# A change to a kernel

A Trainium2 kernel in raw Bass for eight cores. Each change is traced through the code before it is run; then its result is given, and at the end why.

## The inputs

From the reference program:

~~~python
kernel_name = 'mk_metaformer_d1_conv_nchw512_r2_3c65c9'
~~~

The reference program's inputs, by name, type and shape, before any split over the cores:

~~~text
x: float32 [8, 256, 32, 32]
L0_conv_wq: float32 [256, 256]
L0_conv_bq: float32 [256]
L0_conv_wk: float32 [256, 256]
L0_conv_bk: float32 [256]
L0_conv_wv: float32 [256, 256]
L0_conv_bv: float32 [256]
L0_conv_wo: float32 [256, 256]
L0_conv_bo: float32 [256]
L0_ffn_W_gate: float32 [256, 8]
L0_ffn_b_gate: float32 [8]
L0_ffn_W_thr: float32 [256, 1]
L0_ffn_b_thr: float32 [1]
L0_ffn_W_exp: float32 [8, 256, 256]
L0_ffn_b_exp: float32 [8, 256]
~~~

## The kernel

This version passes the check below. Parts that the changes do not touch are left out, as marked.

~~~python
from contextlib import ExitStack
import concourse.bass as bass
import concourse.mybir as mybir
from concourse.alu_op_type import AluOpType as ALU
F32 = mybir.dt.float32
F32R = mybir.dt.float32r
ACT = mybir.ActivationFunctionType
AX = mybir.AxisListType
CORES = 8
P = 128
C, SIDE = 256, 32
L = SIDE * SIDE
K2 = C // P
TILES = L // P
PAIRS = TILES // 2
HEADS, HD = 8, 32
E = 8
EPS_ATT = 1e-6
EPS_LN1 = 1e-6
EPS_LN2 = 1e-5
THRESHOLD = 0.25
NO_WEIGHT = 1e-30
GC = 10
WC = GC + E * C
CM = C + 2
STACK = 96
ROWS = E + 1
ACCS = 5
EXPERT_BANKS = 3
WARM_UP = 4
B_COLS = 3 * C + E + 1
B_ROW = 96
GATE_OPS = 8
GROUPS = [slice(0, GC + 2 * C)] + [slice(GC + 2 * g * C, GC + 2 * (g + 1) * C) for g in (1, 2, 3)]
PIECES = [(0, 0), (1, 0), (0, 1), (1, 1), (0, 2), (1, 2), (0, 3), (1, 3)]
DVE_PIECES = (0, 1, 2, 3, 4, 5)
def need(engine, semaphore, count):
    if count > 0:
        engine.wait_ge(semaphore, count)
def real(t):
    return 0 <= t < TILES
def pair(p):
    return slice(2 * p, 2 * p + 2)
def half(i):
    return slice(i * P, (i + 1) * P)
def build(nc, x_cm, x_tm, wk, wq, wv, wo, b_rows, b_value, w_gated, b_exp, out):
    ctx = ExitStack()
    with ctx:
        def sb(name, shape, dt=F32):
            return ctx.enter_context(nc.sbuf_tensor(name, shape, dt))
        def bank(name):
            return ctx.enter_context(nc.psum_tensor(name, [P, 512], F32))
        def sem(name):
            return ctx.enter_context(nc.semaphore(name))
        def f32(ap):
            return ap.bitcast(F32)
# ... lines 57 to 107 left out
        x2 = sb("x2", [P, 4, C])
        square = sb("square", [P, C])
        power = sb("power", [P, 4])
        var2 = sb("var2", [P, 4])
        rstd2 = sb("rstd2", [P, 4])
        n2_hi = sb("n2_hi", [P, 2, K2, P], F32R)
        n2_lo = sb("n2_lo", [P, 2, K2, P], F32R)
        logit = sb("logit", [P, 2, E + 1])
        neg_max = sb("neg_max", [P, 2])
        thr_exp = sb("thr_exp", [P, 2])
        thr_den = sb("thr_den", [P, 2])
        thr_inv = sb("thr_inv", [P, 2])
        cut = sb("cut", [P, 2])
        w_top = sb("w_top", [P, 2])
        w_inv = sb("w_inv", [P, 2])
        w_scale = sb("w_scale", [P, 2, E])
        w_row = sb("w_row", [P, 4, ROWS])
        w_stack = sb("w_stack", [P, 2, STACK], F32R)
        w_turn = sb("w_turn", [STACK, 2, P], F32R)
        acc = sb("acc", [P, 2, C])
        acc_last = sb("acc_last", [P, 2, C])
        scaled = sb("scaled", [P, 2, 2, C])
        scaled7 = sb("scaled7", [P, 2, C])
        b_term = sb("b_term", [P, 2, C])
        pair_sum = sb("pair_sum", [P, C])
        bias_sum = sb("bias_sum", [P, C])
        triple = sb("triple", [P, C])
        y = sb("y", [P, TILES, C])
        banks = [bank(f"bank{i}") for i in range(8)]
        k_banks = q_banks = banks[0:4]
        expert_banks = banks[0:EXPERT_BANKS]
        p_be = banks[3]
        turn_banks = banks[4:6]
        p_o, p_tq = banks[4], banks[5]
        p_xk, p_kv = banks[6], banks[7]
        p_tn, p_g = banks[6], banks[7]
        p_bkq, p_bog = banks[6], banks[7]
        p_ksum = banks[6][:, C:2 * C]
        p_sixth = banks[6][:, 0:C]
        mix_banks = (p_o, p_kv)
        G_EXP = GC + C + 2
# ... lines 149 to 152 left out
        def expert_bank(t, n):
            return expert_banks[(4 * t + n) % EXPERT_BANKS]
        def expert_columns(t, e):
            return expert_bank(t, (e - 1) // 2)[:, (e - 1) % 2 * C:((e - 1) % 2 + 1) * C]
        ld_w = [sem("ld_wk"), sem("ld_wq")]
# ... lines 158 to 169 left out
        shift1_set, mean1_set, n1_set, x_res_set = sem("shift1_set"), sem("mean1_set"), sem("n1_set"), sem("x_res_set")
        k_projected, k_t_set, k_exp_set, k_set = sem("k_projected"), sem("k_t_set"), sem("k_exp_set"), sem("k_set")
        keys_added, k_acc_step, k_fold_set = sem("keys_added"), sem("k_acc_step"), sem("k_fold_set")
        ksum_done, k_sum_set, xk_set, kv_done = sem("ksum_done"), sem("k_sum_set"), sem("xk_set"), sem("kv_done")
        kv_set, mix_done, mix_set = sem("kv_set"), sem("mix_done"), sem("mix_set")
        q_projected, q_t_set, q_exp_set, q_set = sem("q_projected"), sem("q_t_set"), sem("q_exp_set"), sem("q_set")
        q_dot_dve, q_dot_gp, den_set, den_e_set, z_set = (
            sem("q_dot_dve"), sem("q_dot_gp"), sem("den_set"), sem("den_e_set"), sem("z_set"))
        qz_dve, qz_gp, q_turned, q_turn_set = sem("qz_dve"), sem("qz_gp"), sem("q_turned"), sem("q_turn_set")
        attended, x2_set, power_set, rstd2_step = sem("attended"), sem("x2_set"), sem("power_set"), sem("rstd2_step")
        n_turned, n2_hi_set, n2_lo_set = sem("n_turned"), sem("n2_hi_set"), sem("n2_lo_set")
        gated, gate_step, thr_exp_set, g_exp_set = sem("gated"), sem("gate_step"), sem("thr_exp_set"), sem("g_exp_set")
        w_scale_set, w_set = sem("w_scale_set"), sem("w_set")
        experts_done, acc_step = sem("experts_done"), sem("acc_step")
        scaled_set, scaled7_set, b_term_set = sem("scaled_set"), sem("scaled7_set"), sem("b_term_set")
        pair_set, bias_sum_set, triple_set, y_set = sem("pair_set"), sem("bias_sum_set"), sem("triple_set"), sem("y_set")
        w_stack_step, w_turned, w_turn_set, be_done = (
            sem("w_stack_step"), sem("w_turned"), sem("w_turn_set"), sem("be_done"))
        last_step, odd_set = sem("last_step"), sem("odd_set")
        CONSTS = 8 + P // HD
        def flat(ap):
            return ap.rearrange("p k l -> p (k l)")
        def heads(ap):
            return ap.rearrange("p t (h d) -> p (t h) d", h=HEADS)
        block = ctx.enter_context(nc.Block())
        @block.sync
        def _(sp):
            def load_image(p):
                sp.dma_start(x_in[:, p].rearrange("p k l -> p (k l)"), x_cm[p]).then_inc(cm_loaded[p], 16)
            def load_tokens(p):
                sp.dma_start(x_tok[:, pair(p)].rearrange("p t c -> p (t c)"), x_tm[p]).then_inc(tm_loaded[p], 16)
            def load_experts(g):
                at = GROUPS[g]
                width = at.stop - at.start
                sp.dma_start(we_raw[:, :, at], w_gated[:, 2 * at.start:2 * at.stop].rearrange("p (k c) -> p k c", c=width)
                             ).then_inc(ld_e[g], 16)
            def load_projection(n, m):
                sp.dma_start(wkq_t[:, n], m).then_inc(ld_w[n], 16)
            load_projection(0, wk)
            load_image(0)
            load_tokens(0)
            load_image(1)
            load_tokens(1)
            load_image(2)
            load_tokens(2)
            load_image(3)
            load_projection(1, wq)
            load_tokens(3)
            load_experts(0)
            sp.dma_start(wo_raw[:, :, :], wo).then_inc(ld_wo, 16)
            load_experts(1)
            sp.dma_start(wv_t[:, :, :], wv).then_inc(ld_wv, 16)
            sp.dma_start(be_raw[:, :], b_exp).then_inc(ld_be, 16)
            load_experts(2)
            load_experts(3)
            for t in range(TILES - 1):
                sp.wait_ge(y_set, t + 1)
                sp.dma_start(out[t], y[:, t]).then_inc(y_stored, 16)
            sp.wait_ge(last_step, 9)
            sp.dma_start(out[TILES - 1], y[:, TILES - 1]).then_inc(y_stored, 16)
            sp.wait_ge(y_stored, 16 * TILES)
        @block.gpsimd
        def _(gp):
            gp.memset(b_pad[0:B_ROW, :], 0.0).then_inc(pad_set, 1)
            gp.memset(ident[:, :], 0.0).then_inc(const_set, 1)
            gp.wait_ge(const_set, 1)
            gp.affine_select(out=ident[:, :], in_=ident[:, :], compare_op=ALU.not_equal, fill=1.0, base=0,
                             pattern=[[-1, P]], channel_multiplier=1).then_inc(const_set, 1)
            gp.memset(neg_one[:, :], -1.0).then_inc(const_set, 1)
            gp.memset(neg_half[:, :], -0.5).then_inc(const_set, 1)
            gp.memset(zeros[:, :], 0.0).then_inc(const_set, 1)
            gp.memset(wo_c[:, :, C:CM], 0.0).then_inc(const_set, 1)
            gp.memset(f32(w_stack[:, :, :]), 0.0).then_inc(const_set, 1)
            gp.memset(mask[:, :, :], 0.0).then_inc(const_set, 1)
            gp.wait_ge(const_set, 8)
            for h in range(P // HD):
                at = slice(h * HD, (h + 1) * HD)
                gp.memset(mask[at, :, at], 1.0).then_inc(const_set, 1)
            gp.wait_ge(const_set, CONSTS)
            def scale_input(p):
                gp.wait_ge(stats1_set, 2 * p + 2)
                gp.tensor_scalar(var1[:, pair(p)], stats1[:, pair(p), 1], EPS_LN1, 1.0, ALU.add, ALU.mult).then_inc(var1_set, 1)
                gp.wait_ge(var1_set, p + 1)
                gp.tensor_tensor(rstd1[:, pair(p)], var1[:, pair(p)], neg_half[:, 0:2], ALU.pow).then_inc(rstd1_set, 1)
                gp.wait_ge(rstd1_set, p + 1)
                for t in (2 * p, 2 * p + 1):
                    gp.tensor_scalar(shift1[:, t:t + 1], stats1[:, t, 0:1], rstd1[:, t:t + 1], -1.0,
                                     ALU.mult, ALU.mult).then_inc(shift1_set, 1)
            def add_up_keys(p):
                gp.wait_ge(k_set, p + 1)
                if p > 1:
                    gp.wait_ge(k_acc_step, p - 1)
                gp.tensor_tensor(k_acc[:, :], k_o[:, pair(0)] if p == 1 else k_acc[:, :], k_o[:, pair(p)],
                                 ALU.add).then_inc(k_acc_step, 1)
            def fold_keys():
                gp.wait_ge(k_acc_step, PAIRS - 1)
                gp.tensor_tensor(k_fold[:, :], k_acc[:, 0], k_acc[:, 1], ALU.add).then_inc(k_fold_set, 1)
            def add_bias(p):
                if p == 0:
                    gp.wait_ge(bias_set, 2)
                gp.wait_ge(tm_loaded[p], 16)
                gp.tensor_tensor(x_res[:, pair(p)], x_tok[:, pair(p)], b_o.unsqueeze(1).to_broadcast([P, 2, C]),
                                 ALU.add).then_inc(x_res_set, 1)
            def experts_low(n):
                k, cols = PIECES[n][0], GROUPS[PIECES[n][1]]
                gp.wait_ge(we_hi_set, n + 1)
                gp.tensor_tensor(we_lo[:, k, cols], we_raw[:, k, cols], f32(we_hi[:, k, cols]),
                                 ALU.subtract).then_inc(we_lo_gp, 1)
            def dot_queries(p):
                gp.wait_ge(k_sum_set, 1)
                gp.wait_ge(q_set, p + 1)
                need(gp, den_set, p - 1)
                gp.tensor_tensor(q_dot[:, p % 2], q_o[:, pair(p)], k_sum[:, :].unsqueeze(1).to_broadcast([P, 2, C]),
                                 ALU.mult).then_inc(q_dot_gp, 1)
            def scale_queries(p):
                gp.wait_ge(z_set, p + 1)
                need(gp, q_turned, p - 1)
                gp.tensor_tensor(heads(qz[:, p % 2]), heads(q_o[:, pair(p)]),
                                 z[:, pair(p)].rearrange("p t h -> p (t h)").unsqueeze(2).to_broadcast([P, 2 * HEADS, HD]),
                                 ALU.mult).then_inc(qz_gp, 1)
            def scale_tokens(t):
                i = t % 4
                gp.wait_ge(power_set, t + 1)
                need(gp, w_scale_set, t - 3)
                gp.tensor_scalar(var2[:, i:i + 1], power[:, i:i + 1], 1.0 / C, EPS_LN2, ALU.mult, ALU.add).then_inc(rstd2_step, 1)
                gp.wait_ge(rstd2_step, 2 * t + 1)
                gp.tensor_tensor(rstd2[:, i:i + 1], var2[:, i:i + 1], neg_half[:, 0:1], ALU.pow).then_inc(rstd2_step, 1)
            def stack_weights(t):
                i, row = t % 2, w_row[:, t % 4]
                gp.wait_ge(w_set, t + 1)
                need(gp, w_turned, t - 1)
                gp.tensor_copy(w_stack[:, i, 0:ROWS], row).then_inc(w_stack_step, 1)
                gp.tensor_copy(w_stack[:, i, 64:64 + ROWS], row).then_inc(w_stack_step, 1)
                gp.wait_ge(w_stack_step, 3 * t + 1)
                gp.tensor_tensor(w_stack[:, i, 32:32 + ROWS], row, f32(w_stack[:, i, 0:ROWS]),
                                 ALU.subtract).then_inc(w_stack_step, 1)
            def add_pair(t):
                gp.wait_ge(scaled_set, 2 * t + 2)
                need(gp, bias_sum_set, t)
                gp.tensor_tensor(pair_sum[:, :], scaled[:, t % 2, 0], scaled[:, t % 2, 1], ALU.add).then_inc(pair_set, 1)
            def add_seventh(t):
                gp.wait_ge(scaled7_set, t + 1)
                gp.wait_ge(pair_set, t + 1)
                need(gp, triple_set, t)
                gp.tensor_tensor(bias_sum[:, :], pair_sum[:, :], scaled7[:, t % 2], ALU.add).then_inc(bias_sum_set, 1)
            def add_biases(t):
                gp.wait_ge(b_term_set, t + 1)
                gp.wait_ge(bias_sum_set, t + 1)
                need(gp, y_set, t)
                gp.tensor_tensor(triple[:, :], bias_sum[:, :], b_term[:, t % 2], ALU.add).then_inc(triple_set, 1)
            def finish(t):
                gp.wait_ge(acc_step, ACCS * (t + 1))
                gp.wait_ge(triple_set, t + 1)
                gp.tensor_tensor(y[:, t], acc[:, t % 2], triple[:, :], ALU.add).then_inc(y_set, 1)
            def step(s):
                if s > 0:
                    if real(s + 1):
                        scale_tokens(s + 1)
                    add_seventh(s - 1)
                stack_weights(s)
                if s == 1:
                    scale_queries(2)
                    dot_queries(3)
                if s == 3:
                    scale_queries(3)
                if s > 0:
                    add_biases(s - 1)
                    finish(s - 1)
                if s in (1, 3):
                    add_bias((s + 3) // 2)
                if s < TILES - 1:
                    add_pair(s)
            scale_input(0)
            scale_input(1)
            scale_input(2)
            add_bias(0)
            scale_input(3)
            add_up_keys(1)
            add_up_keys(2)
            add_up_keys(3)
            fold_keys()
            gp.wait_ge(qz_dve, 1)
            experts_low(6)
            dot_queries(1)
            experts_low(7)
            scale_tokens(0)
            scale_queries(1)
            scale_tokens(1)
            add_bias(1)
            dot_queries(2)
            for s in range(TILES):
                step(s)
        @block.scalar
        def _(act):
            act.dma_start(b_pad[B_ROW:B_ROW + 1, :], b_rows).then_inc(ld_b, 16)
            act.dma_start(b_v[:, :], b_value).then_inc(ld_bv, 16)
            def projection_biases():
                act.wait_ge(bias_spread, 1)
                act.activation(b_kq1[:, :], p_bkq[:, :], ACT.Identity, bias=1.0).then_inc(bias_set, 1)
            def other_biases():
                act.wait_ge(bias_spread, 2)
                act.activation(b_og[:, :], p_bog[:, 0:C + E + 1], ACT.Copy).then_inc(bias_set, 1)
            def output_weights():
                act.wait_ge(ld_wo, 16)
                act.wait_ge(const_set, CONSTS)
                for k in range(K2):
                    act.activation(wo_c[:, k, 0:C], wo_raw[:, k], ACT.Copy, scale=-1.0 / C,
                                   accum_out=wo_c[:, k, C:C + 1]).then_inc(wo_mean, 1)
                for k in range(K2):
                    act.wait_ge(wo_mean, k + 1)
                    act.activation(wo_c[:, k, 0:C], wo_raw[:, k], ACT.Identity, bias=wo_c[:, k, C:C + 1]).then_inc(wo_set, 1)
            def output_bias():
                act.wait_ge(bias_set, 2)
                act.activation(bo_copy[:, :], b_o, ACT.Copy, scale=1.0 / C, accum_out=bo_mean[:, :]).then_inc(bo_mean_set, 1)
            def biases_high():
                act.wait_ge(ld_be, 16)
                act.activation(be_top[:, :], be_raw[:, :], ACT.Copy).then_inc(be_hi_set, 1)
                act.activation(be[0:64, :], be_raw[0:64, :], ACT.Copy).then_inc(be_hi_set, 1)
            def experts_high(n):
                k, g = PIECES[n]
                act.wait_ge(ld_e[g], 16)
                act.activation(we_hi[:, k, GROUPS[g]], we_raw[:, k, GROUPS[g]], ACT.Copy).then_inc(we_hi_set, 1)
            def normalise(p):
                act.wait_ge(shift1_set, 2 * p + 2)
                for t in (2 * p, 2 * p + 1):
                    act.activation(n1[:, t], x_tok[:, t], ACT.Identity, bias=shift1[:, t:t + 1],
                                   scale=rstd1[:, t:t + 1]).then_inc(n1_set, 1)
            def keys_exp(p):
                if p == 0:
                    act.wait_ge(const_set, CONSTS)
                act.wait_ge(k_t_set, 2 * p + 2)
                act.activation(flat(k_e[:, pair(p)]), k_banks[p][:, :], ACT.Exp, bias=neg_one[:, :]).then_inc(k_exp_set, 1)
            def queries_exp(p):
                act.wait_ge(q_t_set, 2 * p + 2)
                act.activation(flat(q_e[:, pair(p)]), q_banks[p][:, :], ACT.Exp,
                               bias=neg_one[:, :]).then_inc(q_exp_set, 1)
            def key_sums_out():
                act.wait_ge(ksum_done, 1)
                act.activation(k_sum[:, :], p_ksum, ACT.Copy).then_inc(k_sum_set, 1)
            def products_out():
                act.wait_ge(keys_added, PAIRS)
                act.activation(xk[:, :], p_xk[:, :], ACT.Copy).then_inc(xk_set, 1)
            def mix_out():
                for d in range(K2):
                    act.wait_ge(mix_done, d + 1)
                    act.activation(mix[:, d], mix_banks[d][:, 0:CM], ACT.Copy).then_inc(mix_set, 1)
            def queries_out(p):
                act.wait_ge(q_turned, p + 1)
                need(act, attended, 2 * (p - 1))
                act.activation(q_turn[:, p % 2].rearrange("p t k l -> p (t k l)"), p_tq[:, :], ACT.Copy).then_inc(q_turn_set, 1)
            def token_power(t):
                i = t % 4
                act.wait_ge(x2_set, 2 * t + 1)
                need(act, rstd2_step, 2 * (t - 4) + 1)
                act.activation(square[:, :], x2[:, i], ACT.Square, accum_out=power[:, i:i + 1]).then_inc(power_set, 1)
            def tokens_high(t):
                act.wait_ge(n_turned, t + 1)
                need(act, experts_done, 4 * (t - 1))
                act.activation(flat(n2_hi[:, t % 2]), p_tn[:, 0:C], ACT.Copy).then_inc(n2_hi_set, 1)
            def gate_exp(t):
                i = t % 2
                act.wait_ge(gate_step, GATE_OPS * t + 1)
                act.activation(thr_exp[:, i:i + 1], logit[:, i, E:E + 1], ACT.Exp, scale=-1.0).then_inc(thr_exp_set, 1)
                act.wait_ge(gate_step, GATE_OPS * t + 2)
                act.activation(g_exp, logit[:, i, 0:E], ACT.Exp, bias=neg_max[:, i:i + 1],
                               accum_out=g_sum).then_inc(g_exp_set, 1)
            def scale_pair(t):
                i = t % 2
                act.wait_ge(experts_done, 4 * t + 2)
                act.wait_ge(w_scale_set, t + 1)
                need(act, pair_set, t - 1)
                act.activation(scaled[:, i, 0], expert_columns(t, 3), ACT.Copy, scale=w_scale[:, i, 3:4]).then_inc(scaled_set, 1)
                act.activation(scaled[:, i, 1], expert_columns(t, 4), ACT.Copy, scale=w_scale[:, i, 4:5]).then_inc(scaled_set, 1)
            def scale_seventh(t):
                i = t % 2
                act.wait_ge(experts_done, 4 * t + 4)
                need(act, bias_sum_set, t - 1)
                act.activation(scaled7[:, i], expert_columns(t, 7), ACT.Copy, scale=w_scale[:, i, 7:8]).then_inc(scaled7_set, 1)
            def start_odd_chain():
                t = TILES - 1
                act.wait_ge(w_scale_set, t + 1)
                act.wait_ge(experts_done, 4 * t + 1)
                act.activation(acc_last[:, 1], expert_columns(t, 1), ACT.Copy, scale=w_scale[:, t % 2, 1:2]).then_inc(odd_set, 1)
            def weights_out(t):
                act.wait_ge(w_turned, t + 1)
                need(act, be_done, t - 1)
                to_turn = p_tq if t == TILES - 1 else p_be
                act.activation(w_turn[:, t % 2], to_turn[0:STACK, 0:P], ACT.Copy).then_inc(w_turn_set, 1)
            def bias_out(t):
                act.wait_ge(be_done, t + 1)
                need(act, triple_set, t - 1)
                act.activation(b_term[:, t % 2], p_be[:, 0:C], ACT.Copy).then_inc(b_term_set, 1)
            def step(s):
                if s == TILES - 1:
                    gate_exp(s)
                if s > 0:
                    weights_out(s - 1)
                    scale_seventh(s - 1)
                if 0 < s < TILES - 1:
                    gate_exp(s)
                if real(s + 1):
                    tokens_high(s + 1)
                if s % 2 == 0 and real(s + 2):
                    queries_out(s // 2 + 1)
                if s < TILES - 1:
                    scale_pair(s)
                else:
                    start_odd_chain()
                if s > 0:
                    bias_out(s - 1)
                if real(s + 2):
                    token_power(s + 2)
                if s == TILES - 1:
                    weights_out(s)
            projection_biases()
            other_biases()
            keys_exp(0)
            normalise(0)
            normalise(1)
            keys_exp(1)
            normalise(2)
            keys_exp(2)
            experts_high(0)
            normalise(3)
            keys_exp(3)
            experts_high(1)
            experts_high(2)
            output_bias()
            experts_high(3)
            queries_exp(0)
            output_weights()
            products_out()
            key_sums_out()
# ... lines 503 to 519 left out
        def _(dve):
            def weights_in(n):
                dve.wait_ge(w_mean_done, n + 1)
                for k in range(K2):
                    dve.tensor_tensor(kq_w[n][:, k], turn_banks[n][:, 0:C], wkq_t[:, n, k], ALU.add).then_inc(w_set_in, 1)
            def biases_low():
                dve.wait_ge(be_hi_set, 1)
                dve.tensor_tensor(be[64:STACK, :], be_raw[64:STACK, :], f32(be_top[64:STACK, :]),
                                  ALU.subtract).then_inc(be_set, 1)
            def experts_low(n):
                k, cols = PIECES[n][0], GROUPS[PIECES[n][1]]
                dve.wait_ge(we_hi_set, n + 1)
                dve.tensor_tensor(we_lo[:, k, cols], we_raw[:, k, cols], f32(we_hi[:, k, cols]),
                                  ALU.subtract).then_inc(we_lo_dve, 1)
            def input_stats(p):
                dve.wait_ge(tm_loaded[p], 16)
                for t in (2 * p, 2 * p + 1):
                    dve.bn_stats(sums1[:, t], x_tok[:, t]).then_inc(sums1_set, 1)
                for t in (2 * p, 2 * p + 1):
                    dve.wait_ge(sums1_set, t + 1)
                    dve.bn_aggr(stats1[:, t], sums1[:, t]).then_inc(stats1_set, 1)
            def input_means():
                dve.wait_ge(bo_mean_set, 1)
                dve.wait_ge(stats1_set, TILES)
                dve.tensor_scalar(mean1[:, :], stats1[:, :, 0], bo_mean[:, :], None, ALU.add).then_inc(mean1_set, 1)
            def keys_out(p):
                if p == 0:
                    dve.wait_ge(bias_set, 1)
                dve.wait_ge(k_projected, 2 * p + 2)
                dve.wait_ge(rstd1_set, p + 1)
                for i in range(2):
                    t, at = 2 * p + i, slice(i * C, (i + 1) * C)
                    dve.scalar_tensor_tensor(k_banks[p][:, at], k_banks[p][:, at], rstd1[:, t:t + 1], b_kq1[:, 0:C],
                                             ALU.mult, ALU.add).then_inc(k_t_set, 1)
            def keys_map(p):
                dve.wait_ge(k_exp_set, p + 1)
                dve.scalar_tensor_tensor(flat(k_o[:, pair(p)]), flat(k_e[:, pair(p)]), 1.0, k_banks[p][:, :],
                                         ALU.min, ALU.max).then_inc(k_set, 1)
            def queries_in(p):
                dve.wait_ge(q_projected, 2 * p + 2)
                for i in range(2):
                    t, at = 2 * p + i, slice(i * C, (i + 1) * C)
                    dve.scalar_tensor_tensor(q_banks[p][:, at], q_banks[p][:, at], rstd1[:, t:t + 1],
                                             b_kq1[:, C:2 * C], ALU.mult, ALU.add).then_inc(q_t_set, 1)
            def queries_map(p):
                dve.wait_ge(q_exp_set, p + 1)
                dve.scalar_tensor_tensor(flat(q_o[:, pair(p)]), flat(q_e[:, pair(p)]), 1.0,
                                         q_banks[p][:, :],
                                         ALU.min, ALU.max).then_inc(q_set, 1)
            def dot_queries(p):
                dve.wait_ge(q_set, p + 1)
                dve.wait_ge(k_sum_set, 1)
                dve.tensor_tensor(q_dot[:, p % 2], q_o[:, pair(p)], p_ksum.unsqueeze(1).to_broadcast([P, 2, C]),
                                  ALU.mult).then_inc(q_dot_dve, 1)
            def denominator_sums(p):
                if p == 0:
                    dve.wait_ge(q_dot_dve, 1)
                else:
                    dve.wait_ge(q_dot_gp, p)
                dve.tensor_reduce(den[:, pair(p)].rearrange("p t h -> p (t h)"), heads(q_dot[:, p % 2]), AX.X,
                                  ALU.add).then_inc(den_set, 1)
            def invert_denominators(p):
                dve.wait_ge(den_set, p + 1)
                dve.tensor_scalar(den_e[:, pair(p)], den[:, pair(p)], EPS_ATT, None, ALU.add).then_inc(den_e_set, 1)
                dve.wait_ge(den_e_set, p + 1)
                dve.reciprocal(z[:, pair(p)], den_e[:, pair(p)]).then_inc(z_set, 1)
            def scale_queries(p):
                dve.wait_ge(z_set, p + 1)
                dve.tensor_tensor(heads(qz[:, p % 2]), heads(q_o[:, pair(p)]),
                                  z[:, pair(p)].rearrange("p t h -> p (t h)").unsqueeze(2).to_broadcast([P, 2 * HEADS, HD]),
                                  ALU.mult).then_inc(qz_dve, 1)
            def mask_kv():
                dve.wait_ge(kv_done, 1)
                dve.wait_ge(const_set, CONSTS)
                dve.tensor_tensor(flat(kv[:, :, :]), p_kv[:, 0:C], flat(mask[:, :, :]), ALU.mult).then_inc(kv_set, 1)
            def residual(t):
                dve.wait_ge(attended, t + 1)
                dve.wait_ge(x_res_set, t // 2 + 1)
                if t == 0:
                    dve.wait_ge(mean1_set, 1)
                need(dve, n_turned, t - 3)
                need(dve, w_stack_step, 3 * (t - 3))
                need(dve, power_set, t - 3)
                dve.scalar_tensor_tensor(x2[:, t % 4], p_o[:, 0:C], mean1[:, t:t + 1], x_res[:, t],
                                         ALU.subtract, ALU.add).then_inc(x2_set, 1)
                dve.tensor_tensor(w_row[:, t % 4, E:ROWS], mean1[:, t:t + 1], p_o[:, C:C + 1], ALU.subtract).then_inc(x2_set, 1)
            def tokens_low(t):
                dve.wait_ge(n2_hi_set, t + 1)
                dve.tensor_tensor(flat(n2_lo[:, t % 2]), p_tn[:, 0:C], f32(flat(n2_hi[:, t % 2])),
                                  ALU.subtract).then_inc(n2_lo_set, 1)
            def gate_logits(t):
                i = t % 2
                if t == 0:
                    dve.wait_ge(bias_set, 2)
                dve.wait_ge(gated, t + 1)
                dve.wait_ge(rstd2_step, 2 * t + 2)
                dve.scalar_tensor_tensor(logit[:, i], p_g[:, 0:E + 1], rstd2[:, t % 4:t % 4 + 1], b_g,
                                         ALU.mult, ALU.add).then_inc(gate_step, 1)
                dve.wait_ge(gate_step, GATE_OPS * t + 1)
                dve.tensor_reduce(neg_max[:, i:i + 1], logit[:, i, 0:E], AX.X, ALU.max, negate=True).then_inc(gate_step, 1)
            def gate_choice(t):
                i = t % 2
                at = slice(i, i + 1)
                dve.wait_ge(thr_exp_set, t + 1)
                dve.tensor_scalar(thr_den[:, at], thr_exp[:, at], 1.0, 1.0 / THRESHOLD, ALU.add, ALU.mult).then_inc(gate_step, 1)
                dve.wait_ge(gate_step, GATE_OPS * t + 3)
                dve.reciprocal(thr_inv[:, at], thr_den[:, at]).then_inc(gate_step, 1)
                dve.wait_ge(gate_step, GATE_OPS * t + 4)
                dve.wait_ge(g_exp_set, t + 1)
                dve.tensor_tensor(cut[:, at], g_sum, thr_inv[:, at], ALU.mult).then_inc(gate_step, 1)
                dve.wait_ge(gate_step, GATE_OPS * t + 5)
                dve.scalar_tensor_tensor(chosen, g_exp, cut[:, at], zeros[:, :], ALU.subtract, ALU.max,
                                         accum_out=w_sum).then_inc(gate_step, 1)
                dve.wait_ge(gate_step, GATE_OPS * t + 6)
                dve.tensor_scalar(w_top[:, at], w_sum, NO_WEIGHT, None, ALU.max).then_inc(gate_step, 1)
                dve.wait_ge(gate_step, GATE_OPS * t + 7)
                dve.reciprocal(w_inv[:, at], w_top[:, at]).then_inc(gate_step, 1)
                dve.wait_ge(gate_step, GATE_OPS * t + 8)
                need(dve, scaled7_set, t - 1)
                dve.tensor_scalar(w_scale[:, i], chosen, w_inv[:, at], rstd2[:, t % 4:t % 4 + 1],
                                  ALU.mult, ALU.mult).then_inc(w_scale_set, 1)
                dve.tensor_scalar(w_row[:, t % 4, 0:E], chosen, w_inv[:, at], None, ALU.mult).then_inc(w_set, 1)
            def add(t, e, base=None):
                i = t % 2
                psum = p_g[:, GC:GC + C]
                if e:
                    psum = expert_columns(t, e)
                    dve.wait_ge(acc_step, ACCS * t + (e if e < 3 else e - 2))
                    dve.wait_ge(experts_done, 4 * t + (e - 1) // 2 + 1)
                else:
                    dve.wait_ge(w_scale_set, t + 1)
                    need(dve, y_set, t - 1)
                dve.scalar_tensor_tensor(acc[:, i], psum, w_scale[:, i, e:e + 1], acc[:, i] if base is None else base,
                                         ALU.mult, ALU.add).then_inc(acc_step, 1)
            def step(s):
                gate_choice(s)
                add(s, 0, x2[:, s % 4])
                if s > 0:
                    add(s, 1)
                if real(s + 1):
                    tokens_low(s + 1)
                if s == 0:
                    add(s, 1)
                add(s, 2)
                if s == 0:
                    queries_map(3)
                add(s, 5)
                if s == 0:
                    add(s, 6)
                    denominator_sums(2)
                    invert_denominators(2)
                if s == 2:
                    denominator_sums(3)
                    invert_denominators(3)
                if real(s + 2):
                    residual(s + 2)
                if real(s + 1):
                    gate_logits(s + 1)
                if s == 0:
                    biases_low()
                if s > 0:
                    add(s, 6)
            def last_step_of_all():
                t, i = TILES - 1, (TILES - 1) % 2
                even, odd, odd_sum = acc_last[:, 0], acc_last[:, 1], p_g[:, GC:GC + C]
                gate_choice(t)
                def add_last(e, chain, base, source, ready, own=0):
                    need(dve, last_step, own)
                    dve.wait_ge(experts_done, 4 * t + ready)
                    dve.scalar_tensor_tensor(chain, source, w_scale[:, i, e:e + 1], base, ALU.mult, ALU.add).then_inc(last_step, 1)
                dve.wait_ge(w_scale_set, t + 1)
                dve.scalar_tensor_tensor(even, p_g[:, GC:GC + C], w_scale[:, i, 0:1], x2[:, t % 4], ALU.mult, ALU.add).then_inc(last_step, 1)
                dve.wait_ge(odd_set, 1)
                add_last(2, even, even, expert_columns(t, 2), 1, 1)
                add_last(3, odd, odd, expert_columns(t, 3), 2)
                add_last(4, even, even, expert_columns(t, 4), 2, 2)
                add_last(5, odd_sum, odd, expert_columns(t, 5), 3, 3)
                add_last(6, even, even, p_sixth, 4, 4)
                dve.wait_ge(last_step, 6)
                dve.tensor_tensor(even, odd_sum, even, ALU.add).then_inc(last_step, 1)
                dve.wait_ge(last_step, 7)
                dve.wait_ge(be_done, TILES)
                dve.tensor_tensor(even, p_o[:, 0:C], even, ALU.add).then_inc(last_step, 1)
                dve.wait_ge(last_step, 8)
                dve.wait_ge(experts_done, 4 * t + 5)
                dve.scalar_tensor_tensor(y[:, t], expert_columns(t, 7), w_scale[:, i, 7:8], even,
                                         ALU.mult, ALU.add).then_inc(last_step, 1)
            dve.memset(cen_n[:, :], -1.0 / C).then_inc(ones_set, 1)
            dve.memset(ones[:, :], 1.0).then_inc(ones_set, 1)
            weights_in(0)
            input_stats(0)
            keys_out(0)
            input_stats(1)
            keys_map(0)
            input_stats(2)
            keys_out(1)
            keys_out(2)
            input_stats(3)
            keys_map(1)
            weights_in(1)
            keys_map(2)
            keys_out(3)
            keys_map(3)
            queries_in(0)
            experts_low(0)
# ... lines 725 to 751 left out
        def _(pe):
            def product(to, terms, first=True, last=True):
                for n, (a, b) in enumerate(terms):
                    m = pe.matmul(to, a, b, start=first and n == 0, stop=last and n == len(terms) - 1)
                return m
            def parts(a, b):
                return [(a[k], b[k]) for k in range(K2)]
            def chunks(buf, at):
                return [buf[:, k, at] for k in range(K2)]
            def warm_up(n):
                for _ in range(n):
                    pe.matmul(p_kv[:, 0:P], cen_n[:, :], cen_n[:, :], start=True, stop=True)
            def spread_biases(to, at):
                pe.wait_ge(ones_set, 2)
                pe.wait_ge(pad_set, 1)
                pe.wait_ge(ld_b, 16)
                pe.matmul(to[:, 0:at.stop - at.start], ones[0:B_ROW + 1, :], b_pad[:, at], start=True, stop=True).then_inc(bias_spread, 1)
            def weight_means(n):
                pe.wait_ge(ld_w[n], 16)
                product(turn_banks[n][:, 0:C], [(cen_n[:, :], wkq_t[:, n, k]) for k in range(K2)]).then_inc(w_mean_done, 1)
            def project(t, n, to, signal):
                p, i = t // 2, t % 2
                product(to[:, i * C:(i + 1) * C], [(x_in[:, p, k, half(i)], kq_w[n][:, k]) for k in range(K2)]).then_inc(signal, 1)
            def project_keys(p):
                pe.wait_ge(cm_loaded[p], 16)
                if p == 0:
                    for k in range(K2):
                        pe.wait_ge(w_set_in, k + 1)
                        first = pe.matmul(k_banks[0][:, 0:C], x_in[:, 0, k, half(0)], kq_w[0][:, k], start=k == 0, stop=k == K2 - 1)
                    first.then_inc(k_projected, 1)
                for t in range(2 * p if p else 1, 2 * p + 2):
                    project(t, 0, k_banks[p], k_projected)
            def project_queries(p, tiles=2, at=0):
                if p == 0:
                    pe.wait_ge(w_set_in, 2 * K2)
                pe.wait_ge(k_set, p + 1)
                for t in range(2 * p + at, 2 * p + at + tiles):
                    project(t, 1, q_banks[p], q_projected)
            def add_keys(p):
                pe.wait_ge(n1_set, 2 * p + 2)
                pe.wait_ge(k_set, p + 1)
                for t in (2 * p, 2 * p + 1):
                    for c in range(K2):
                        last = pe.matmul(p_xk[:, c * C:(c + 1) * C], n1[:, t, half(c)], k_o[:, t],
                                         start=t == 0 and c == 0, stop=t == TILES - 1, skip_group_check=True)
                last.then_inc(keys_added, 1)
            def sum_keys():
                pe.wait_ge(k_fold_set, 1)
                pe.wait_ge(ones_set, 2)
                pe.wait_ge(xk_set, 1)
                pe.matmul(p_ksum, ones[:, :], k_fold[:, :], start=True, stop=True).then_inc(ksum_done, 1)
            def form_kv():
                pe.wait_ge(xk_set, 1)
                pe.wait_ge(ld_wv, 16)
                for v in range(K2):
                    for c in range(K2):
                        pe.matmul(p_kv[:, half(v)], wv_t[:, c, half(v)], xk[:, c * C + v * P:c * C + (v + 1) * P],
                                  start=v == 0 and c == 0, stop=False, skip_group_check=True)
            def value_bias():
                pe.wait_ge(k_sum_set, 1)
                pe.wait_ge(ld_bv, 16)
                for v in range(K2):
                    last = pe.matmul(p_kv[:, half(v)], b_v[:, half(v)], k_sum[0:1, half(v)], start=False, stop=True,
                                     skip_group_check=True)
                last.then_inc(kv_done, 1)
            def form_mix():
                pe.wait_ge(kv_set, 1)
                pe.wait_ge(wo_set, K2)
                for d, to in enumerate(mix_banks):
                    pe.matmul(to[:, 0:CM], kv[:, d], wo_c[:, d], start=True, stop=True).then_inc(mix_done, 1)
            def turn_queries(p):
                if p == 0:
# ... lines 824 to 833 left out
            def attend(t):
                p, i = t // 2, t % 2
                pe.wait_ge(q_turn_set, p + 1)
                if t == 0:
                    pe.wait_ge(mix_set, K2)
                need(pe, x2_set, 2 * t)
                product(p_o[:, 0:CM], [(q_turn[:, p % 2, i, k], mix[:, k]) for k in range(K2)]).then_inc(attended, 1)
            def turn_tokens(t):
                pe.wait_ge(x2_set, 2 * t + 1)
                if t == 0:
                    pe.wait_ge(mix_set, 1)
                need(pe, n2_lo_set, t)
                for k in range(K2):
                    last = pe.transpose(p_tn[:, half(k)], x2[:, t % 4, half(k)], ident[:, :])
                last.then_inc(n_turned, 1)
            def weight_columns(t, to, at, width):
                i, cols, all_tokens = t % 2, slice(at, at + width), slice(0, P)
                high, low = chunks(n2_hi[:, i], all_tokens), chunks(n2_lo[:, i], all_tokens)
                w_hi, w_lo = chunks(we_hi, cols), chunks(we_lo, cols)
                product(to, parts(high, w_hi) + parts(high, w_lo), last=False)
                pe.wait_ge(n2_lo_set, t + 1)
                return product(to, parts(low, w_hi), first=False)
            def split_ready(g):
                done = range(1 + max(n for n in range(len(PIECES)) if PIECES[n][1] == g))
                pe.wait_ge(we_lo_dve, len([n for n in done if n in DVE_PIECES]))
                need(pe, we_lo_gp, len([n for n in done if n not in DVE_PIECES]))
            def gate(t):
                if t == 0:
                    split_ready(0)
                    pe.wait_ge(mix_set, K2)
                pe.wait_ge(n2_hi_set, t + 1)
                need(pe, acc_step, ACCS * (t - 1) + 1)
                need(pe, w_set, t)
                weight_columns(t, p_g[:, 0:GC + C], 0, GC + C).then_inc(gated, 1)
            def bank_free(t, n):
                use = 4 * t + n - EXPERT_BANKS
                if use < 0:
                    pe.wait_ge(q_set, n + 1)
                elif use % 4 == 0 and use // 4 == TILES - 1:
                    pe.wait_ge(odd_set, 1)
                    pe.wait_ge(last_step, 2)
                elif use % 4 == 1:
                    pe.wait_ge(scaled_set, 2 * (use // 4) + 2)
                elif use % 4 == 3:
                    pe.wait_ge(scaled7_set, use // 4 + 1)
                elif use % 4 == 0:
                    pe.wait_ge(acc_step, ACCS * (use // 4) + 3)
                else:
                    pe.wait_ge(acc_step, ACCS * (use // 4) + 5)
            def experts(t, n):
                if t == 0:
                    split_ready(min(n + 1, 3))
                bank_free(t, n)
                width = 2 * C if n < 3 else C
                weight_columns(t, expert_bank(t, n)[:, 0:width], GC + (2 * n + 1) * C, width).then_inc(experts_done, 1)
            def turn_weights_out(t):
                pe.wait_ge(w_stack_step, 3 * t + 3)
                if t == 0:
                    pe.wait_ge(q_set, PAIRS)
                if t < TILES - 1:
                    need(pe, b_term_set, t)
                    pe.transpose(p_be[0:STACK, 0:P], f32(w_stack[:, t % 2]), ident[:, :]).then_inc(w_turned, 1)
                else:
                    pe.wait_ge(q_turn_set, PAIRS)
                    pe.transpose(p_tq[0:STACK, 0:P], f32(w_stack[:, t % 2]), ident[:, :]).then_inc(w_turned, 1)
            def expert_biases(t):
                if t == 0:
                    pe.wait_ge(be_hi_set, 2)
                    pe.wait_ge(be_set, 1)
                pe.wait_ge(w_turn_set, t + 1)
                if t == TILES - 1:
                    pe.wait_ge(x2_set, 2 * TILES)
                pe.matmul((p_o if t == TILES - 1 else p_be)[:, 0:C], w_turn[:, t % 2], be[:, :], start=True, stop=True).then_inc(be_done, 1)
            def step(s):
                experts(s, 0)
                experts(s, 1)
                if real(s + 1):
                    turn_tokens(s + 1)
                if s % 2 == 0 and real(s + 2):
                    turn_queries(s // 2 + 1)
                if s > 0:
                    expert_biases(s - 1)
                experts(s, 2)
                if real(s + 2):
                    attend(s + 2)
                if real(s + 1):
                    gate(s + 1)
                experts(s, 3)
                turn_weights_out(s)
            def last_step_of_all():
                s = TILES - 1
                experts(s, 0)
                experts(s, 1)
                expert_biases(s - 1)
                bank_free(s, 2)
                weight_columns(s, expert_columns(s, 5), GC + 5 * C, C).then_inc(experts_done, 1)
                turn_weights_out(s)
                weight_columns(s, p_sixth, GC + 6 * C, C).then_inc(experts_done, 1)
                expert_biases(s)
                experts(s, 3)
            pe.wait_ge(ones_set, 1)
            warm_up(WARM_UP)
            spread_biases(p_bkq, slice(0, 2 * C))
            weight_means(0)
            spread_biases(p_bog, slice(2 * C, B_COLS))
            project_keys(0)
            project_keys(1)
            project_keys(2)
            project_keys(3)
            weight_means(1)
            add_keys(0)
            add_keys(1)
            project_queries(0)
            add_keys(2)
            add_keys(3)
            project_queries(1, 1)
            sum_keys()
# ... lines 951 to 965 left out
def kernel(**inputs):
# ... lines 967 to 970 left out
    def given(name):
        return _np.asarray(inputs[name])
    def fold(a):
        return _np.ascontiguousarray(a.reshape(K2, P, a.shape[-1]).transpose(1, 0, 2))
# ... lines 975 to 1000 left out
    args = [nc.dram_tensor(f"in_{name}", a.shape, _mybir.dt.from_np(a.dtype), kind="ExternalInput").ap()
            for name, a in first.items()]
    args.append(nc.dram_tensor("out_x", (TILES, P, C), _mybir.dt.float32, kind="ExternalOutput").ap())
# ... lines 1004 to 1010 left out
~~~

## The check

Each version is built for the chip and then run in the instruction-level simulator with its race detector on. The run must end, and the outputs must be finite and agree with the reference within bounds. A version can fail by a data race, a semaphore race, a deadlock, NaN or inf, wrong values, a read of memory that it has not written, or a refusal by the build. The simulator fills memory that was never written with NaN and refuses most reads of bytes that still belong to an earlier tile.

## Change 1, to the kernel above

~~~diff
--- before.py
+++ after.py
@@ -31,6 +31,7 @@
 B_COLS = 3 * C + E + 1
 B_ROW = 96
 GATE_OPS = 8
+LAST = (1, 2, "side", 3, 4, 5, "biases", 6, 7)
 GROUPS = [slice(0, GC + 2 * C)] + [slice(GC + 2 * g * C, GC + 2 * (g + 1) * C) for g in (1, 2, 3)]
 PIECES = [(0, 0), (1, 0), (0, 1), (1, 1), (0, 2), (1, 2), (0, 3), (1, 3)]
 DVE_PIECES = (0, 1, 2, 3, 4, 5)
@@ -125,7 +126,8 @@
         w_stack = sb("w_stack", [P, 2, STACK], F32R)
         w_turn = sb("w_turn", [STACK, 2, P], F32R)
         acc = sb("acc", [P, 2, C])
-        acc_last = sb("acc_last", [P, 2, C])
+        acc_last = sb("acc_last", [P, C])
+        side = sb("side", [P, C])
         scaled = sb("scaled", [P, 2, 2, C])
         scaled7 = sb("scaled7", [P, 2, C])
         b_term = sb("b_term", [P, 2, C])
@@ -185,7 +187,7 @@
         pair_set, bias_sum_set, triple_set, y_set = sem("pair_set"), sem("bias_sum_set"), sem("triple_set"), sem("y_set")
         w_stack_step, w_turned, w_turn_set, be_done = (
             sem("w_stack_step"), sem("w_turned"), sem("w_turn_set"), sem("be_done"))
-        last_step, odd_set = sem("last_step"), sem("odd_set")
+        last_step, side_set = sem("last_step"), sem("side_set")
         CONSTS = 8 + P // HD
         def flat(ap):
             return ap.rearrange("p k l -> p (k l)")
@@ -225,7 +227,7 @@
             for t in range(TILES - 1):
                 sp.wait_ge(y_set, t + 1)
                 sp.dma_start(out[t], y[:, t]).then_inc(y_stored, 16)
-            sp.wait_ge(last_step, 9)
+            sp.wait_ge(last_step, len(LAST))
             sp.dma_start(out[TILES - 1], y[:, TILES - 1]).then_inc(y_stored, 16)
             sp.wait_ge(y_stored, 16 * TILES)
         @block.gpsimd
@@ -445,11 +447,10 @@
                 act.wait_ge(experts_done, 4 * t + 4)
                 need(act, bias_sum_set, t - 1)
                 act.activation(scaled7[:, i], expert_columns(t, 7), ACT.Copy, scale=w_scale[:, i, 7:8]).then_inc(scaled7_set, 1)
-            def start_odd_chain():
+            def scale_first():
                 t = TILES - 1
-                act.wait_ge(w_scale_set, t + 1)
-                act.wait_ge(experts_done, 4 * t + 1)
-                act.activation(acc_last[:, 1], expert_columns(t, 1), ACT.Copy, scale=w_scale[:, t % 2, 1:2]).then_inc(odd_set, 1)
+                act.wait_ge(w_set, t + 1)
+                act.activation(side[:, :], p_g[:, GC:GC + C], ACT.Copy, scale=w_scale[:, t % 2, 0:1]).then_inc(side_set, 1)
             def weights_out(t):
                 act.wait_ge(w_turned, t + 1)
                 need(act, be_done, t - 1)
@@ -474,7 +475,7 @@
                 if s < TILES - 1:
                     scale_pair(s)
                 else:
-                    start_odd_chain()
+                    scale_first()
                 if s > 0:
                     bias_out(s - 1)
                 if real(s + 2):
@@ -681,29 +682,26 @@
                     add(s, 6)
             def last_step_of_all():
                 t, i = TILES - 1, (TILES - 1) % 2
-                even, odd, odd_sum = acc_last[:, 0], acc_last[:, 1], p_g[:, GC:GC + C]
                 gate_choice(t)
-                def add_last(e, chain, base, source, ready, own=0):
-                    need(dve, last_step, own)
+                def add_last(e, source, ready, to=None, base=None):
+                    need(dve, last_step, LAST.index(e))
                     dve.wait_ge(experts_done, 4 * t + ready)
-                    dve.scalar_tensor_tensor(chain, source, w_scale[:, i, e:e + 1], base, ALU.mult, ALU.add).then_inc(last_step, 1)
+                    dve.scalar_tensor_tensor(acc_last[:, :] if to is None else to, source, w_scale[:, i, e:e + 1],
+                                             acc_last[:, :] if base is None else base, ALU.mult, ALU.add).then_inc(last_step, 1)
                 dve.wait_ge(w_scale_set, t + 1)
-                dve.scalar_tensor_tensor(even, p_g[:, GC:GC + C], w_scale[:, i, 0:1], x2[:, t % 4], ALU.mult, ALU.add).then_inc(last_step, 1)
-                dve.wait_ge(odd_set, 1)
-                add_last(2, even, even, expert_columns(t, 2), 1, 1)
-                add_last(3, odd, odd, expert_columns(t, 3), 2)
-                add_last(4, even, even, expert_columns(t, 4), 2, 2)
-                add_last(5, odd_sum, odd, expert_columns(t, 5), 3, 3)
-                add_last(6, even, even, p_sixth, 4, 4)
-                dve.wait_ge(last_step, 6)
-                dve.tensor_tensor(even, odd_sum, even, ALU.add).then_inc(last_step, 1)
-                dve.wait_ge(last_step, 7)
+                add_last(1, expert_columns(t, 1), 1, base=x2[:, t % 4])
+                add_last(2, expert_columns(t, 2), 1)
+                dve.wait_ge(last_step, LAST.index("side"))
+                dve.wait_ge(side_set, 1)
+                dve.tensor_tensor(acc_last[:, :], side[:, :], acc_last[:, :], ALU.add).then_inc(last_step, 1)
+                add_last(3, expert_columns(t, 3), 2)
+                add_last(4, expert_columns(t, 4), 2)
+                add_last(5, expert_columns(t, 5), 3)
+                dve.wait_ge(last_step, LAST.index("biases"))
                 dve.wait_ge(be_done, TILES)
-                dve.tensor_tensor(even, p_o[:, 0:C], even, ALU.add).then_inc(last_step, 1)
-                dve.wait_ge(last_step, 8)
-                dve.wait_ge(experts_done, 4 * t + 5)
-                dve.scalar_tensor_tensor(y[:, t], expert_columns(t, 7), w_scale[:, i, 7:8], even,
-                                         ALU.mult, ALU.add).then_inc(last_step, 1)
+                dve.tensor_tensor(acc_last[:, :], p_o[:, 0:C], acc_last[:, :], ALU.add).then_inc(last_step, 1)
+                add_last(6, p_sixth, 4)
+                add_last(7, expert_columns(t, 7), 5, to=y[:, t])
             dve.memset(cen_n[:, :], -1.0 / C).then_inc(ones_set, 1)
             dve.memset(ones[:, :], 1.0).then_inc(ones_set, 1)
             weights_in(0)
@@ -870,7 +868,6 @@
                 if use < 0:
                     pe.wait_ge(q_set, n + 1)
                 elif use % 4 == 0 and use // 4 == TILES - 1:
-                    pe.wait_ge(odd_set, 1)
                     pe.wait_ge(last_step, 2)
                 elif use % 4 == 1:
                     pe.wait_ge(scaled_set, 2 * (use // 4) + 2)
@@ -923,13 +920,13 @@
             def last_step_of_all():
                 s = TILES - 1
                 experts(s, 0)
+                expert_biases(s - 1)
                 experts(s, 1)
-                expert_biases(s - 1)
+                turn_weights_out(s)
                 bank_free(s, 2)
                 weight_columns(s, expert_columns(s, 5), GC + 5 * C, C).then_inc(experts_done, 1)
-                turn_weights_out(s)
+                expert_biases(s)
                 weight_columns(s, p_sixth, GC + 6 * C, C).then_inc(experts_done, 1)
-                expert_biases(s)
                 experts(s, 3)
             pe.wait_ge(ones_set, 1)
             warm_up(WARM_UP)
~~~

### Trace

1. The diff, in order:
   - `LAST` is a new nine-entry tuple.
   - `acc_last` shrinks from [P,2,C] to [P,C], and `side` [P,C] is added. SBUF growth is zero.
   - `odd_set` becomes `side_set`.
   - SP's final wait becomes `len(LAST)`.
   - ACT: `start_odd_chain` (bank of expert 1) becomes `scale_first` (p_g, bank 7, w_scale column 0). Its waits on `w_scale_set` and `experts_done` go, and `w_set` comes in.
   - DVE: the last tile's two chains become one.
   - PE: `bank_free` loses the `odd_set` wait.
   - PE's last step moves `expert_biases(6)`, `turn_weights_out(7)` and `expert_biases(7)` earlier.

2. Counts on `last_step`. DVE order is 1, 2, side, 3, 4, 5, biases, 6, 7, one increment each. `LAST.index` gives 0, 1, 2, 3, 4, 5, 6, 7, 8, so each instruction waits for all its predecessors, and `need` skips the wait at 0. `len(LAST)` = 9 is reached only when `y[:, 7]` is written. Only DVE increments it, so no other increment can meet these waits.

3. Banks of tile 7: `(4*7+n)%3` gives n=0 bank 1, n=1 bank 2, n=2 bank 0, n=3 bank 1. `p_sixth` is bank 6, `p_g` bank 7, `p_o` bank 4, `p_be` bank 3, `p_tq` bank 5.

4. Is bank 1 free when PE writes expert 7 there? `bank_free(7,3)` has use = 28, so `pe.wait_ge(last_step, 2)`. The readers of that bank's previous contents are experts 1 and 2, both now on DVE and exactly the first two increments. ACT no longer reads expert 1, so the dropped `odd_set` wait protected nothing that remains. The other uses: 25 waits `scaled_set` ≥ 14 (ACT's reads of tile 6 experts 3, 4), 26 waits `acc_step` ≥ 35 (experts 5, 6 of tile 6; add 6 is last), 27 waits `scaled7_set` ≥ 7. Each matches its reader.

5. Does every DVE read of an expert wait for the right product? PE increments `experts_done` from 28: n=0 → 29, n=1 → 30, expert 5 → 31, sixth → 32, n=3 → 33. DVE waits 29, 29, 30, 30, 31, 32, 33. All agree, and the moved bias matmuls and transpose increment other semaphores.

6. Does `scale_first` read p_g too soon? It reads `p_g[:, GC:GC+C]`, written by `gate(7)`. ACT ran `gate_exp(7)` earlier, waiting for `gate_step` ≥ 57; that increment comes from `gate_logits(7)`, which waited `gated` ≥ 8. The data is there.

7. Can `scale_first` collide with DVE on bank 7? Lines 149 to 152, which define `chosen`, `g_exp`, `g_sum`, are left out; `G_EXP = GC + C + 2` suggests columns of p_g. Take that worse case. The last DVE instructions reading `chosen` write `w_scale` and then `w_row`; the latter carries `w_set`. ACT waits `w_set` ≥ 8, after both. From then on DVE touches banks 1, 2, 0, 4, 6 but never 7: expert 0 now reaches DVE as `side`, in SBUF. PE's last write to bank 7 is `gate(7)`, already waited for. So this bank has one user left, ACT.

8. `w_scale` itself is signalled by `w_scale_set`, yet ACT waits only for `w_set`, and its latest explicit `w_scale_set` wait was for tile 6. Is the write of `w_scale[:, 1]` complete? The Trainium skill's PSUM page states that the VectorE queue is strict FIFO, and its VectorE page warns that the drain is not a data fence for a same-engine successor with no semaphore. Here the consumer waits on the completion of the following DVE instruction, issued in order behind the `w_scale` write; completion increments fire when an instruction is finished. The printed kernel rests on this order in a second place: `stack_weights(7)` reads `w_row` column E, written by `residual(7)` under `x2_set`, after waiting only `w_set`. Nothing shows an overtaking write, and a full DVE instruction plus a semaphore separates the write from the read. This remains the least directly ordered access.

9. `side` and `acc_last`. ACT writes all of `side` before `side_set` = 1, which DVE waits for. `add_last(1)` writes `acc_last` from base `x2[:, 3]`, so it is never read unwritten. `x2[:, 3]` comes from `residual(7)`; `turn_tokens(7)` on PE waited `x2_set` ≥ 15, and `gated`, which DVE awaited, follows that. Operands: each `scalar_tensor_tensor` has one PSUM tensor, one SBUF pointer scalar and one SBUF tensor; the side add has two SBUF tensors, both from partition 0, so the quadrant hazard does not arise.

10. Moved `expert_biases(6)`. It waits `w_turn_set` ≥ 7, which ACT's `weights_out(6)` raises after reading bank 3, so overwriting bank 3 is ordered. `bias_out(5)`'s read was covered by `b_term_set` ≥ 6 in `turn_weights_out(6)`. ACT reads bank 3 in `bias_out(6)` after `be_done` ≥ 7, and PE does not write it again.

11. Moved `turn_weights_out(7)`. It writes bank 5 after `w_stack_step` ≥ 24 and `q_turn_set` ≥ 4, so ACT's last copy of that bank is over. ACT reads it after `w_turned` ≥ 8. The earlier query transposes (partly left out) precede on PE.

12. Moved `expert_biases(7)` writes bank 4 after `w_turn_set` ≥ 8 and `x2_set` ≥ 16, the last residual read of `p_o`. DVE reads it after `be_done` ≥ 8; no PE write to bank 4 follows. The sixth product then goes to bank 6, whose readers `tokens_high(7)` and `tokens_low(7)` were awaited inside `experts(7,0)`.

13. Can the new order block? PE stops at `turn_weights_out(7)` until GpSimd's `stack_weights(7)`, preceded there by `add_seventh(6)`. That needs `scaled7_set` ≥ 7 (ACT, after `experts_done` ≥ 28, from PE step 6) and `w_set` ≥ 8, from `gate_choice(7)`. `gate_choice(7)` precedes all last adds and needs no tile 7 product. Then `w_turned` = 8 frees ACT's closing `weights_out(7)`; ahead of it stand `scale_first` (needs `w_set` 8) and `bias_out(6)` (needs `be_done` 7, issued by PE earlier, and `triple_set` 5). PE's `expert_biases(7)` follows. DVE needs `be_done` 8 before sixth, and PE issues that bias before sixth. Experts 1 and 2 need 29 only, so `last_step` 2 comes. The chain ends without a cycle.

14. The sum: x2, plus experts 1 to 7 scaled, plus expert 0 as `side`, plus the tile 7 bias. Every term appears once; only the fp32 rounding order differs.

15. Weighing: no fault is found. The riskiest access is ACT's read in `scale_first`, closed by `act.wait_ge(w_set, t + 1)`, on the later of two DVE instructions in FIFO order. The forecast is a pass.

Verdict before the run: it passes the check (chance of passing: 88 in 100).

### Result

The version passed the check.

## Why change 1 passed

A near version failed with a data race:

~~~text
PsumBankConflict: PSUM bank conflict (core 0): DVE READ(bank2) and the earlier Activation READ(bank2) both use PSUM bank 2, partitions 0-31, and nothing orders them: the earlier instruction is Activation instruction #113 and engine DVE is only synchronized with Activation instructions through #108.
Prior Instruction I-610 : ACT Activation wait:S[experts_done]>=30 out=[dt.float32@side_set+256:[[512, 128], [1, 256]]] in=[dt.float32@bank2_set:[[512, 128], [1, 256]], 0, dt.float32@w_scale_set+11:[[16, 128], [1, 1]], 0] func=ActivationFunctionType.Copy  update:S[side_set]++1
[cut]
~~~

From that version to this one (the hunks that bear on the fault; 6 others are left out):

~~~diff
--- before.py
+++ after.py
@@ -457,9 +451,5 @@
                 t = TILES - 1
                 act.wait_ge(w_set, t + 1)
-                act.activation(side[:, 0], p_g[:, GC:GC + C], ACT.Copy, scale=w_scale[:, t % 2, 0:1]).then_inc(side_set, 1)
-            def scale_third():
-                t = TILES - 1
-                act.wait_ge(experts_done, 4 * t + 2)
-                act.activation(side[:, 1], expert_columns(t, 3), ACT.Copy, scale=w_scale[:, t % 2, 3:4]).then_inc(side_set, 1)
+                act.activation(side[:, :], p_g[:, GC:GC + C], ACT.Copy, scale=w_scale[:, t % 2, 0:1]).then_inc(side_set, 1)
             def weights_out(t):
                 act.wait_ge(w_turned, t + 1)
@@ -493,5 +483,4 @@
                 if s == TILES - 1:
                     weights_out(s)
-                    scale_third()
             projection_biases()
             other_biases()
@@ -703,4 +692,8 @@
                 add_last(1, expert_columns(t, 1), 1, base=x2[:, t % 4])
                 add_last(2, expert_columns(t, 2), 1)
+                dve.wait_ge(last_step, LAST.index("side"))
+                dve.wait_ge(side_set, 1)
+                dve.tensor_tensor(acc_last[:, :], side[:, :], acc_last[:, :], ALU.add).then_inc(last_step, 1)
+                add_last(3, expert_columns(t, 3), 2)
                 add_last(4, expert_columns(t, 4), 2)
                 add_last(5, expert_columns(t, 5), 3)
~~~

Bank 7 was the delicate place. `scale_first` moves the read of `p_g[:, GC:GC + C]` to ACT, while DVE has used that bank for the gate logits (where `chosen` lies is left out). `act.wait_ge(w_set, t + 1)` holds ACT until the increment of the last `gate_choice(7)` instruction. After it DVE reads expert banks 1, 2, 0, `p_o` and `p_sixth`, never `p_g`; expert 0 reaches it as `side`, in SBUF, after `side_set`.

The near version gave bank 2 two readers. Its `scale_third` reads `expert_columns(t, 3)`; (28+1)%3 = 2, so expert 4 lies there too. ACT's wait in the message is `experts_done`>=30, and `add_last(4, expert_columns(t, 4), 2)` waits for the same 30; its other wait is on DVE's own `last_step`, and by the message nothing orders it after ACT's read. The message names I-610 on ACT and a DVE read of bank 2; the second instruction is cut, but of the near version's last adds that the diff prints only `add_last(4)` reads bank 2. The passing version drops `scale_third` and adds `add_last(3, expert_columns(t, 3), 2)`, so experts 3 and 4 are read by DVE alone.

The rule comes from the message and the Trainium skill's PSUM page: reads by two engines of one bank and quadrant must be ordered.

The trace in hindsight. Step 7 decided it: one user of bank 7 after `w_set`; steps 3 and 5 place experts 3 and 4 in bank 2 with DVE as reader.

Step 1, "SP's final wait": the changed wait is the one on `last_step` before the last store; SP's final wait, on `y_stored`, is unchanged.

Step 8, "after waiting only w_set": `stack_weights(7)` also has `need(gp, w_turned, t - 1)`, that is 6; this does not cover column E, so its point stands.

Step 13, "needs no tile 7 product": `gate_choice(7)` waits for `thr_exp_set` 8 and `g_exp_set` 8, which rest on the product of `gate(7)`; it needs no tile 7 expert product.

The pass settles step 8's doubt about `w_scale` for the checker; on a chip it is not run. Steps 7 and 11 touch left-out lines; step 7 assumed the worse case.

To carry over. When a scaled copy out of PSUM moves between ACT and DVE, list every reader of that bank afterwards: two engines released by the same producer count, with nothing else to order them, conflict even if both only read, and in different columns.
